# A change to a kernel

A Trainium2 kernel in raw Bass. Each change is traced through the code before it is run; then its result is given, and at the end why.

## The inputs

From the reference program:

~~~python
kernel_name = 'mk_metaformer_d4_conv_nchw256_r4_406051'
~~~

The reference program's inputs, by name, type and shape:

~~~text
x: float32 [8, 64, 16, 16]
L0_conv_Wq: float32 [64, 64]
L0_conv_bq: float32 [64]
L0_conv_Wk: float32 [64, 64]
L0_conv_bk: float32 [64]
L0_conv_Wv: float32 [128, 64]
L0_conv_bv: float32 [128]
L0_conv_Wf: float32 [64, 64]
L0_conv_bf: float32 [64]
L0_conv_bn_gamma: float32 [64]
L0_conv_bn_beta: float32 [64]
L0_conv_bn_mean: float32 [64]
L0_conv_bn_var: float32 [64]
L0_ffn_router_w: float32 [8, 64]
L0_ffn_w1: float32 [8, 64, 64]
L0_ffn_b1: float32 [8, 64]
L0_ffn_w2: float32 [8, 64, 64]
L0_ffn_b2: float32 [8, 64]
L1_conv_qkv_w: float32 [192, 64]
L1_conv_qkv_b: float32 [192]
L1_conv_fc_w: float32 [4, 4]
L1_conv_fc_b: float32 [4]
L1_conv_ln_g: float32 [16]
L1_conv_ln_b: float32 [16]
L1_conv_proj_w: float32 [64, 64]
L1_conv_proj_b: float32 [64]
L1_ffn_gate_w: float32 [64, 16]
L1_ffn_gate_b: float32 [16]
L1_ffn_w1: float32 [16, 64, 128]
L1_ffn_w2: float32 [16, 64, 128]
L1_ffn_w3: float32 [16, 128, 64]
L2_conv_phi_w: float32 [24, 256]
L2_conv_phi_b: float32 [24]
L2_conv_rms_w: float32 [256]
L2_conv_alpha_pre: float32 [1]
L2_conv_alpha_post: float32 [1]
L2_conv_alpha_res: float32 [1]
L2_conv_conv_w: float32 [64, 64, 3, 3]
L2_conv_conv_b: float32 [64]
L2_ffn_router_w: float32 [8, 64]
L2_ffn_w1: float32 [8, 64, 64]
L2_ffn_b1: float32 [8, 64]
L2_ffn_w2: float32 [8, 64, 64]
L2_ffn_b2: float32 [8, 64]
L3_conv_codebook: float32 [256, 64]
L3_ffn_gate_w: float32 [64, 8]
L3_ffn_gate_b: float32 [8]
L3_ffn_W1: float32 [8, 64, 128]
L3_ffn_b1: float32 [8, 128]
L3_ffn_W2: float32 [8, 128, 64]
L3_ffn_b2: float32 [8, 64]
~~~

## The kernel

This version passes the check below. Parts that the changes do not touch are left out, as marked.

~~~python
import concourse.bass as bass
from concourse import mybir
from contextlib import ExitStack
B, C, H, W = 8, 64, 16, 16
P = 128
NT = B * H * W // P
HALF = NT // 2
NPIX = H * W
DILS = (1, 2, 4, 8)
PADX = 8
CODES = 256
EPS_C, EPS_T = 1e-6, 1e-5
# ... lines 13 to 16 left out
       dict(E=16, D2=128, act="silu", skip=False, norm=True, swiglu=True),
       dict(E=8, D2=64, act="gelu", skip=True, norm=True, swiglu=False),
       dict(E=8, D2=128, act="gelu", skip=False, norm=False, swiglu=False)]
PACKS = {
# ... lines 21 to 30 left out
    "l2": [("samebatch", P, P), ("phi", 64, 96), ("rms", 64, 4), ("phib", P, 24), ("alpha", P, 24),
# ... lines 32 to 62 stand in the diff
    at, where = 0, {}
    for name, rows, cols in spec:
        where[name] = (at, rows, cols)
        at += cols
    return where, at
def metaformer(nc: bass.Bass, dram, codebook, out):
# ... lines 69 to 71 left out
    AX = mybir.AxisListType.X
    ctx = ExitStack()
    with ctx:
        def sb(name, shape, dt=fp32):
            return ctx.enter_context(nc.sbuf_tensor(name, shape, dt))
        def sem(name):
            return ctx.enter_context(nc.semaphore(name))
        packs, K = {}, {}
        kvx_mem = sb("kvx_mem", [P, 3 * (NT + 2 * PADX) * 2 * C])
        staged_at = NT * 256
        for pk, spec in PACKS.items():
# ... lines 83 to 90 left out
        where, width = pack_columns(HALF_PACK)
        packs["half"] = sb("pack_half", [P, width], fp16)[:, :]
        for name, (at, rows, cols) in where.items():
            K[name] = packs["half"][0:rows, at:at + cols]
        at, _, cols = where["sel0"]
        K["sel0_rows"] = packs["half"][0:P, at:at + cols]
        at, _, cols = where["sel3"]
        K["sel3_rows"] = packs["half"][0:P, at:at + cols]
        WH, WL = {}, {}
        for _, name in SPLIT + [("", "mix"), ("", "projs")]:
# ... lines 101 to 105 left out
        base = sb("base", [P, NT, C])
# ... lines 107 to 112 stand in the diff
        veps = sb("veps", [P, 64])
# ... lines 114 to 143 left out
        stk = q1
# ... lines 145 to 187 left out
        rm = [sb(f"rm{i}", [P, NT]) for i in range(6)]
# ... lines 189 to 191 left out
        DEPTH = 8
# ... lines 193 to 195 left out
        gw = kvx_mem[:, ring:2 * ring].rearrange("p (a c) -> p a c", a=DEPTH)
# ... lines 197 to 201 left out
        psum = ctx.enter_context(nc.psum_tensor("psum", [P, 8 * 512], fp32))
# ... lines 203 to 209 stand in the diff
            "h_out act_out cb_out weighted out_added pair_weighed last_weighed pair_folded routed b2_both acc_copied acc_T skip_added unit_high unit_low_vec unit_low_pool second_out acc_in "
# ... lines 211 to 213 left out
            "ce_ready conv_out cb_sq norm_out norm_set z_squared zz_ready norm_rows_set cb_rows_in iota_set onehot_ready onehot_T onehot_in picked dot_out nd_ready max_ready idx_ready gathered0 gathered1 gathered2 gathered3 stored").split()}
# ... lines 215 to 221 stand in the diff
            return chunks * sum(units[a] for a in SPREAD if a < m)
        def added_before(m):
            return chunks * sum(units[a] for a in DIRECT if a < m)
        def low_on_pool(m, k):
            return MOE[m]["swiglu"] or k % 2 == 1
# ... lines 227 to 232 stand in the diff
        LOGIT_ORDER = [(r, i) for r in (1, 0, 2) for i in range(4)]
# ... lines 234 to 238 left out
        PITCH = (NT + PADX) * C
# ... lines 240 to 252 left out
        @block.sync
# ... lines 254 to 260 stand in the diff
            sp.dma_start(phisum[64:128, :], phisum[0:64, :]).then_inc(S["phis_copied"], 16)
            for c in range(chunks):
                sp.wait_ge(S["out_added"], added_before(3) + (2 * units[3] if c < 2 else 4 * units[3] - 3 + c))
# ... lines 264 to 274 left out
            def weight_lows(names):
                for name in names:
                    pool.wait_ge(S["weight_high"], HIGHS.index(name) + 1)
                    cols = K[name].shape[1]
                    pool.wait_ge(S["weight_scaled"], POOL_LOWS.index(name) + 1)
                    for at in range(0, cols, SPLIT_COLS):
                        part = slice(at, min(at + SPLIT_COLS, cols))
                        last = nc.gpsimd.tensor_tensor(WL[name][:, part], K[name][:, part], WH[name][:, part],
                                                       ALU.subtract)
                    last.then_inc(S["weight_low_pool"], 1)
# ... lines 285 to 299 left out
            nc.gpsimd.tensor_tensor(center[:, :], center[:, :], K["ident"], ALU.add).then_inc(S["center_set"], 1)
            nc.gpsimd.tensor_scalar(negid, K["ident"], -1 / WSCALE, 1.0, ALU.mult, ALU.mult)\
# ... lines 302 to 333 left out
            nc.gpsimd.tensor_tensor(cb2, K["cbT"], K["cbT"], ALU.mult).then_inc(S["cb_sq"], 1)
# ... lines 335 to 344 left out
        def _(act):
# ... lines 346 to 353 left out
            def split(name, between=None):
                src = {"stk": stk, "fln": fx}.get(name, xn)
                for c in range(2 if name in AFTER_MOE else 0, chunks):
                    high(name, c, src)
                if between:
                    between()
                if name in TRN:
                    act.wait_ge(S["halves_T"], 2 * TRN.index(name) + 1)
                    nc.scalar.activation(xs[:, 0:1024], bank[6][:, :].bitcast(fp16), ACT.Copy)\
                        .then_inc(S["chan_act"], 1)
            def copy_out(m, c):
                done = SPREAD.index(m) * chunks + c
                act.wait_ge(S["second_out"], first_unit[m] + units[m] * (c + 1))
                if done >= 2:
# ... lines 368 to 373 stand in the diff
                    .then_inc(S["res_chan"], 1)
# ... lines 375 to 377 left out
            def tanhs(m):
# ... lines 379 to 385 stand in the diff
                E = cfg["E"]
# ... lines 387 to 396 left out
                N = chunks * units[m]
                if m == 3:
                    for k in range(0, N, 2):
                        n = first_unit[m] + k
                        q, e, c = last_unit(k)
                        act.wait_ge(S["h_out"], n + 2)
                        if n >= DEPTH:
                            act.wait_ge(S["second_out"], n - DEPTH + 2)
# ... lines 405 to 421 stand in the diff
                                .then_inc(S["comb_act"], 1)
# ... lines 423 to 433 left out
                for k in range(N + LAG + 1):
# ... lines 435 to 441 left out
                    if k < N:
# ... lines 443 to 449 stand in the diff
                        act.wait_ge(S["weighted"], n + 1)
                        nc.scalar.activation(gh[:, n % DEPTH, :], gw[:, n % DEPTH, :], ACT.Copy)\
                            .then_inc(S["unit_high"], 1)
            def weight_high(name):
                act.wait_ge(loaded[PACK_OF[name]], 16)
                nc.scalar.activation(WH[name], K[name], ACT.Copy, scale=WSCALE).then_inc(S["weight_high"], 1)
            def low_pieces_in(first, last):
                for n in range(first, last):
                    name, piece, where = LOW_PIECES[n]
                    act.wait_ge(S["low_difference"], n + 1)
                    nc.scalar.activation(WL[name][:, piece], bank[where][:, :], ACT.Copy, scale=WSCALE)\
                        .then_inc(S["weight_low_act"], 1)
# ... lines 462 to 469 left out
            nc.scalar.activation(wc[:, :], bank[5][:, 0:256], ACT.Copy).then_inc(S["wc_in"], 1)
            act.wait_ge(S["x_T"], 2)
# ... lines 472 to 504 stand in the diff
# ... lines 505 to 516 left out
            for h in range(2):
                act.wait_ge(S["cent_ready"], h + 1)
# ... lines 519 to 525 stand in the diff
                act.wait_ge(S["stack_T"], x + 1)
                nc.scalar.activation(stack[:, :, x, :], bank[2 + x % 4][:, 0:3 * P].rearrange("p (r t) -> p r t", r=3),
                                     ACT.Copy).then_inc(S["stack_act"], 1)
# ... lines 529 to 538 left out
            for h in range(2):
                act.wait_ge(S["bias_scaled"], 1)
# ... lines 541 to 547 stand in the diff
# ... lines 548 to 557 left out
            for q in range(len(PICK_PAIRS)):
# ... lines 559 to 565 stand in the diff
# ... lines 566 to 571 left out
            def bc(ap, n):
                return ap.unsqueeze(len(ap.shape)).broadcast_to(list(ap.shape) + [n])
            def row(ap, n):
                return ap.unsqueeze(1).broadcast_to([ap.shape[0], n] + list(ap.shape[1:]))
# ... lines 576 to 583 left out
                V.scalar_tensor_tensor(part, tmp, ROOT_A, tmp, ALU.add, ALU.mult).then_inc(S["vec_step"], 1)
# ... lines 585 to 587 left out
            def rsqrt(dst, src, n, bits=None, part=None):
                if bits is None:
                    bits, part = seed[:, 0:n], step_part[:, 0:n]
                seq(V.tensor_scalar(dst.bitcast(i32), src.bitcast(i32), -0.5, float(ROOT_SEED), ALU.mult, ALU.add))
# ... lines 592 to 598 stand in the diff
                src = {"stk": stk, "fln": fx}.get(name, xn)
                for c in range(2 if name in AFTER_MOE else 0, chunks):
                    low(name, c, src)
# ... lines 602 to 607 stand in the diff
# ... lines 608 to 626 left out
                V.tensor_tensor(gap[:, t], st[:, :, 1], st[:, :, 4], ALU.subtract).then_inc(S["vec_step"], 1)
# ... lines 628 to 637 left out
                V.scalar_tensor_tensor(part, tmp, ROOT_A, tmp, ALU.add, ALU.mult).then_inc(S["vec_step"], 1)
# ... lines 639 to 647 left out
            def early_norm(step):
# ... lines 649 to 676 left out
                elif step < 19:
                    x = slice(4 * (step - 17), 4 * (step - 17) + 4)
                    last = V.scalar_tensor_tensor(xn[:, x, :], bc(mean[:, x], C), -0.5, res[:, x, :], ALU.mult, ALU.add)
# ... lines 680 to 689 left out
            def ln(s, src, eps):
# ... lines 691 to 693 left out
# ... lines 694 to 700 stand in the diff
                dve.wait_ge(S["vec_step"], steps[0] - 1)
# ... lines 702 to 709 stand in the diff
                for (_, Ex, _, _, _), d in zip(A, D):
# ... lines 711 to 715 left out
                for (_, Ex, _, _, _), d in zip(A, D):
                    last = V.scalar_tensor_tensor(Ex, Ex, 1 / WSCALE, bc(d[2], E), ALU.mult, ALU.mult)
# ... lines 718 to 723 left out
            def routing(m):
# ... lines 725 to 728 left out
                A = [[a[:, t, 0:E] for a in (rl, rp, rk, o1, o2)] for t in halves]
                D = [[a[:, t] for a in rm] for t in halves]
                if m == 0:
# ... lines 732 to 755 stand in the diff
                    alternate(V.scalar_tensor_tensor(Kk, L, 0.0, rank, ALU.is_equal, ALU.mult))
# ... lines 757 to 836 left out
            def turned_units(m):
# ... lines 838 to 848 left out
                def add_skip(c):
                    t = slice(4 * c, 4 * c + 4)
                    V.tensor_tensor(res[:, t, :], res[:, t, :], xn[:, t, :], ALU.add).then_inc(S["skip_added"], 1)
                for k in range(N):
# ... lines 853 to 859 stand in the diff
# ... lines 860 to 1002 left out
                    last = V.tensor_tensor(mix[q, :], mix[q, :], K["ident"][q, 64 * h:64 * h + 64], ALU.add)
# ... lines 1004 to 1026 left out
                V.tensor_copy(phisum[0:64, 24:88], K["ident"][0:64, 0:64])
# ... lines 1028 to 1034 left out
            def weight_lows(names):
                for name in names:
                    dve.wait_ge(S["weight_high"], HIGHS.index(name) + 1)
                    V.scalar_tensor_tensor(WL[name], K[name], WSCALE, WH[name], ALU.mult, ALU.subtract)\
                        .then_inc(S["weight_low_vec"], 1)
# ... lines 1040 to 1093 left out
            for j in range(4):
                if j % 2 == 0:
                    dve.wait_ge(S["gexp_ready"], j + 2)
                    seq(V.reciprocal(small[:, 12 + j:14 + j], small[:, 8 + j:10 + j]))
# ... lines 1098 to 1104 stand in the diff
                t = slice(8 * j, 8 * j + 8)
# ... lines 1106 to 1108 left out
                tile_stats(res, 8 * j, 8 * j + 8, signal=(j == 1))
# ... lines 1110 to 1116 stand in the diff
                project_in(n)
# ... lines 1118 to 1214 left out
                V.tensor_tensor(f3[:, q, :], f3[:, q, :], bc(rstd[:, q], 16), ALU.mult).then_inc(S["src_ready"], 1)
# ... lines 1216 to 1296 left out
            for c in range(chunks):
                for n in (2 * c, 2 * c + 1):
# ... lines 1299 to 1306 left out
                    last = V.tensor_tensor(res[:, t, :], res[:, t, :], codes, ALU.add)
                seq(last)
# ... lines 1309 to 1315 stand in the diff
            T = nc.tensor
            ident = K["ident"]
            def transposed(name):
                for j in range(2):
                    if name in AFTER_MOE:
# ... lines 1321 to 1330 stand in the diff
            def project(dst, x, name):
                T.matmul(dst, xs[:, P * x:P * x + P], WH[name], start=True, stop=False)
# ... lines 1333 to 1339 stand in the diff
            def split_weights(name):
                if name in POOL_LOWS:
                    pe.wait_ge(S["weight_low_pool"], POOL_LOWS.index(name) + 1)
                elif name in TENSOR_LOWS:
                    pe.wait_ge(S["weight_low_act"], len(LOW_PIECES))
                else:
                    pe.wait_ge(S["weight_low_vec"], VEC_LOWS.index(name) + 1)
# ... lines 1347 to 1368 left out
            def moe(m):
                cfg = MOE[m]
                E, U = cfg["E"], units[m]
                N = chunks * U
                n0 = first_unit[m]
                ahead = 0 if cfg["swiglu"] else 1
                early_units = 2 if cfg["swiglu"] else 4
# ... lines 1376 to 1397 stand in the diff
                        pe.wait_ge(S["weighted"], n - 1)
                    T.matmul(bank[4 + k % 2][:, :], K["sel0_rows"][:, P * un:P * un + P], cT[:, 512 * c:512 * c + 512],
                             start=True, stop=True).then_inc(S["cb_out"], 1)
                def second(k):
# ... lines 1402 to 1405 left out
                    if k >= 8 and k % 2 == 0:
                        pe.wait_ge(S["out_added"], added_before(m) + k - 6)
                    if m == 3 and k % 2 == 0:
# ... lines 1409 to 1423 stand in the diff
                                              skip_group_check=True)
                    mm.then_inc(S["second_out"], 1)
                def tile_pairs(ap):
                    return ap.rearrange("p (u h k) -> p h u k", h=2, k=P)
                def turned_second(k):
                    n, c, un = n0 + k, k // U, k % U
                    acc = bank[6 + c % 2]
                    if un == 0:
                        if SPREAD.index(m) * chunks + c >= 2:
                            pe.wait_ge(S["acc_in"], SPREAD.index(m) * chunks + c - 1)
                        for b in range(2):
                            for h in range(2):
                                T.matmul(acc[64 * h:64 * h + 64, 0:256], b2s[:, b, :],
                                         tile_pairs(cT[:, 512 * c:512 * c + 512])[:, h],
                                         start=(b == 0), stop=False, skip_group_check=True)
# ... lines 1439 to 1445 stand in the diff
                    done = SPREAD.index(m) * chunks + c
                    pe.wait_ge(S["acc_copied"], done + 1)
                    for u in range(2):
# ... lines 1449 to 1465 stand in the diff
                    keep_warm(2)
# ... lines 1467 to 1469 left out
                if m in SPREAD:
# ... lines 1471 to 1479 left out
                    pe.wait_ge(S["comb_vec"], SPREAD.index(m) + 1)
                    pe.wait_ge(S["b2_ready"], SPREAD.index(m) + 1)
                if m == 3:
# ... lines 1483 to 1490 stand in the diff
                    return
# ... lines 1492 to 1524 left out
            def warm_on_zeros(n, unused):
                for _ in range(n):
                    T.matmul(bank[unused][:, :], cT[:, 0:P], cT[:, 0:512], start=True, stop=True)
# ... lines 1528 to 1540 left out
            def whole_weights(n):
                name, piece, where = LOW_PIECES[n]
                pe.wait_ge(loaded[PACK_OF[name]], 16)
                T.matmul(bank[where][:, :], ident, K[name][:, piece], start=True, stop=False)
            def low_differences(first, last, highs_only=False):
                for n in range(first, last):
                    if not highs_only:
                        whole_weights(n)
                    name, piece, where = LOW_PIECES[n]
                    pe.wait_ge(S["weight_high"], HIGHS.index(name) + 1)
                    T.matmul(bank[where][:, :], negid, WH[name][:, piece], start=False, stop=True)\
                        .then_inc(S["low_difference"], 1)
# ... lines 1553 to 1562 left out
# ... lines 1563 to 1575 stand in the diff
                for e in range(2):
                    for h in range(2):
                        tt = 2 * (2 * j + e) + h
                        for a in range(2):
                            q = slice(64 * h + 32 * a, 64 * h + 32 * a + 32)
                            mm = T.matmul(bank[4][q, 64 * j:64 * j + 64], qkv[:, tt, 64 + 32 * a:96 + 32 * a],
# ... lines 1582 to 1588 stand in the diff
# ... lines 1589 to 1592 left out
# ... lines 1593 to 1611 stand in the diff
# ... lines 1612 to 1615 left out
            for j in range(2):
# ... lines 1617 to 1622 left out
# ... lines 1623 to 1634 stand in the diff
# ... lines 1635 to 1666 left out
            for name, weight, done in (("stk", "mix", "mix_out"), ("fln", "projs", "proj_out")):
# ... lines 1668 to 1674 left out
# ... lines 1675 to 1682 stand in the diff
# ... lines 1683 to 1710 left out
# ... lines 1711 to 1717 stand in the diff
                pool_tile(x)
            conv_tile(0)
# ... lines 1720 to 1726 stand in the diff
# ... lines 1727 to 1744 left out
# ... lines 1745 to 1752 stand in the diff
# ... lines 1753 to 1774 left out
            for q in range(len(PICK_PAIRS)):
# ... lines 1776 to 1785 left out
                for i in (2 * q, 2 * q + 1):
                    for a in range(2):
# ... lines 1788 to 1795 stand in the diff
# ... lines 1796 to 1854 left out
    for name, E, per, size in (("sel0", 8, 2, 1.0), ("sel3", 8, 1, 1.0)):
# ... lines 1856 to 1858 left out
        where, width = pack_columns(spec)
        a = np.zeros((P, width), dtype)
        for name, (at, rows, cols) in where.items():
# ... lines 1862 to 1865 left out
    for pk, spec in PACKS.items():
# ... lines 1867 to 1877 left out
~~~

## The check

Each version is built for the chip and then run in the instruction-level simulator with its race detector on. The run must end, and the outputs must be finite and agree with the reference within bounds. A version can fail by a data race, a semaphore race, a deadlock, NaN or inf, wrong values, a read of memory that it has not written, or a refusal by the build. The simulator fills memory that was never written with NaN and refuses most reads of bytes that still belong to an earlier tile. The race detector takes semaphore waits and drains, with what follows from them, as order. Queue order serves between TensorE's matmuls and transposes, except in the row-tile case below; on another engine it does not order a compute instruction's write after an earlier compute instruction's read, whatever the distance. It also counts as data races, when nothing orders them, two engines on one PSUM bank and 32-partition quadrant, reads included; two matmuls from different row tiles of one tiling mode into one bank and quadrant; and two Pool instructions in which different Q7 cores both read or both write the same 16 partitions, the cores being counted from each operand's start partition. A wait on an engine's compute instruction covers its earlier compute instructions. Most reads of SBUF or PSUM bytes last written under another tensor's name are refused, padding included.

## Change 1, to the kernel above

~~~diff
--- before.py
+++ after.py
@@ -32,31 +32,28 @@
            ("convw", P, 576), ("convb", P, 64), ("cbT", P, CODES), ("first64", P, 1)],
     "w2": [("w2_0", P, 256), ("w2_2", P, 256)],
     "m0": [("w1_0", P, 512)],
-    "m1": [("w1_1", P, 2048), ("wu_1", P, 2048), ("w2_1", P, 1024)],
+    "m1": [("w1_1", P, 2048), ("wu_1", P, 2048)],
+    "m1b": [("w2_1", P, 1024)],
     "m2": [("w1_2", P, 512)],
-    "m3": [("w1_3", P, 1024), ("w2_3", P, 512)],
+    "m3": [("w1_3", P, 1024)],
+    "m3b": [("w2_3", P, 512)],
 }
 FIRST = P + 256
 PICK_PAIRS = (3, 5, 7)
 PICKED = [2 * n + h for n in PICK_PAIRS for h in range(2)]
 IN_ROUTING = 5
-STAGED = ("m0", "m1", "m2", "m3")
+STAGED = ("m1b", "m3b")
 WSCALE = 64.0
 CSCALE = 16.0
 SPREAD = [0, 2]
 DIRECT = [1, 3]
-SPLIT = [("r", "rw0"), ("m0", "w1_0"), ("r", "rw1"), ("m1", "w1_1"),
-         ("m1", "wu_1"), ("m1", "w2_1"), ("l2", "convw"), ("r", "rw2"), ("m2", "w1_2"), ("l2", "cbT"),
-         ("r", "rw3"), ("m3", "w1_3"), ("m3", "w2_3")]
+SPLIT = [("m1b", "w2_1"), ("m3b", "w2_3"), ("l2", "convw"), ("l2", "cbT")]
 SPLIT_COLS = 512
 PACK_OF = {name: pk for pk, name in SPLIT}
-HIGHS = ["w1_1", "wu_1", "w2_1", "w1_3", "rw0", "w1_0", "rw1", "rw2", "w1_2", "rw3", "w2_3",
-         "convw", "cbT"]
+HIGHS = ["w2_1", "w2_3", "convw", "cbT"]
 POOL_LOWS = ["convw", "cbT"]
-LOW_PIECES = [(name, slice(512 * n, 512 * n + 512), where)
-              for name, wheres in (("w1_1", (6, 7, 0, 1)), ("wu_1", (0, 1, 4, 5)), ("w2_1", (4, 5)), ("w1_3", (6, 7)))
-              for n, where in enumerate(wheres)]
-TENSOR_LOWS = ["w1_1", "wu_1", "w2_1", "w1_3"]
+LOW_PIECES = [("w2_1", slice(0, 512), 4), ("w2_1", slice(512, 1024), 5)]
+TENSOR_LOWS = ["w2_1"]
 VEC_LOWS = [name for name in HIGHS if name not in POOL_LOWS + TENSOR_LOWS]
 HALF_PACK = [("identh", P, P), ("rowshift", P, 3 * P), ("sel0", 16, 4 * P), ("sel3", 16, 8 * P)]
 def pack_columns(spec):
@@ -107,6 +104,7 @@
         xn = sb("xn", [P, NT, C])
         xt = sb("xt", [P, NT, 2, C], fp16)
         xs = sb("xs", [P, NT * P], fp16)
+        xc = xs[:, :].bitcast(fp32)
         bst = sb("bst", [P, NT, 6])
         mean = sb("mean", [P, NT])
         gap = sb("gap", [P, NT])
@@ -203,7 +201,7 @@
         bank = [psum[:, 512 * i:512 * i + 512] for i in range(8)]
         loaded = {pk: sem("loaded_" + pk) for pk in packs}
         S = {n: sem(n) for n in (
-            "x_half c0_first vec_step src_ready high_ready low_ready halves_T chan_act chan_vec weight_scaled weight_high weight_low_pool weight_low_vec weight_low_act low_difference "
+            "tokens_T tokens_act tokens_vec x_half c0_first vec_step src_ready high_ready low_ready halves_T chan_act chan_vec weight_scaled weight_high weight_low_pool weight_low_vec weight_low_act low_difference "
             "consts_set ones_set negid_set mask4_set center_set centred wc_in x_T x_chan wq_centred wq_in res_T res_chan qkv_out qkv_in sq_ready qk_normed q_T q_chan kv_out kv_sq "
             "norm_begun kvn_out heads_ready gate_out gmax_ready gexp_ready gated wf_in wf_out "
             "logits_out sub_ready second_max tanh_ready exp_ready comb_ready comb_T comb_act comb_vec b2_ready "
@@ -215,7 +213,9 @@
         block = ctx.enter_context(nc.Block())
         chunks = 4
         SPL = ["ln1", "stk", "fln", "ln3", "ln4", "ln5", "ln6", "ln7"]
-        TRN = [x for x in SPL if x != "ln4"]
+        HALVED = ["stk", "fln", "ln4", "ln6"]
+        TRN = [x for x in HALVED if x != "ln4"]
+        WHOLE = ["ln1", "ln3", "ln5", "ln7"]
         units = [m["E"] * m["D2"] // P for m in MOE]
         first_unit = [chunks * sum(units[:m]) for m in range(4)]
         def spreads(m):
@@ -227,6 +227,10 @@
         def lows(m, k, pool):
             before = sum(low_on_pool(a, b) == pool for a in DIRECT if a < m for b in range(chunks * units[a]))
             return before + sum(low_on_pool(m, b) == pool for b in range(k + 1))
+        def rows_of(h):
+            return slice(64 * h, 64 * h + 64)
+        def slot(n, at, cols):
+            return psum[:, 1024 * (n % 2):1024 * (n % 2) + 1024].rearrange("p (h r) -> p h r", h=2)[:, :, at:at + cols]
         def last_unit(k):
             return k // 16, k % 16 // 2, 2 * (k // 16) + k % 2
         AFTER_MOE = ("ln2", "ln4", "ln6")
@@ -254,7 +258,7 @@
         def _(sp):
             sp.dma_start(packs["x"][:, 0:HALF * C], dram["x"][:, 0:HALF * C]).then_inc(S["x_half"], 16)
             sp.dma_start(packs["x"][:, HALF * C:NT * C], dram["x"][:, HALF * C:NT * C]).then_inc(loaded["x"], 16)
-            for pk in ("r", "m1", "l2", "m3"):
+            for pk in ("r", "m1b", "l2", "m1", "m3b", "m3"):
                 sp.dma_start(packs[pk], dram[pk]).then_inc(loaded[pk], 16)
             sp.dma_start(cb_rows[:, :, :], codebook.rearrange("(a p) c -> p a c", p=P)).then_inc(S["cb_rows_in"], 16)
             sp.wait_ge(S["phis_ready"], 1)
@@ -368,6 +372,9 @@
                     act.wait_ge(S["acc_T"], done - 1)
                 nc.scalar.activation(acc_out[:, c % 2, :], bank[6 + c % 2][:, 0:256], ACT.Copy)\
                     .then_inc(S["acc_copied"], 1)
+            def tokens_in(name):
+                act.wait_ge(S["tokens_T"], 2 * WHOLE.index(name) + 1)
+                nc.scalar.activation(xc[:, 0:512], bank[6], ACT.Copy).then_inc(S["tokens_act"], 1)
             def channels_in(half, where):
                 act.wait_ge(S["res_T"], half + 1)
                 nc.scalar.activation(x_channels[:, 512 * half:512 * half + 512], bank[where][:, :], ACT.Copy)\
@@ -379,7 +386,7 @@
                 for h in range(2):
                     act.wait_ge(S["second_max"], 2 * m + h + 1)
                     t = slice(HALF * h, HALF * h + HALF)
-                    nc.scalar.activation(rm[1][:, t], rm[3][:, t], ACT.Tanh, scale=0.5 if m == 1 else 0.5 / WSCALE)\
+                    nc.scalar.activation(rm[1][:, t], rm[3][:, t], ACT.Tanh, scale=0.5)\
                         .then_inc(S["tanh_ready"], 1)
             def moe(m):
                 cfg = MOE[m]
@@ -405,17 +412,18 @@
                         for dst, done in ((g, "act_out"), (gh, "unit_high")):
                             nc.scalar.activation(dst[:, n % DEPTH:n % DEPTH + 2, :].rearrange("p a c -> p (a c)"),
                                                  psum[:, 512 * (k % 4):512 * (k % 4) + 1024], ACT.Gelu,
-                                                 bias=K["b1_3"][:, e:e + 1], scale=1 / WSCALE).then_inc(S[done], 2)
+                                                 bias=K["b1_3"][:, e:e + 1]).then_inc(S[done], 2)
                     return
                 if m in SPREAD:
                     for k in range(N):
                         n = first_unit[m] + k
-                        act.wait_ge(S["h_out"], n + 1)
+                        act.wait_ge(S["h_out"], n - k % 2 + 2)
                         if n >= DEPTH:
                             act.wait_ge(S["second_out"], n - DEPTH + 1)
-                        nc.scalar.activation(g[:, n % DEPTH, :], bank[k % 4][:, :], ACT.Gelu,
-                                             bias=K[f"b1_{m}"][:, k % units[m]:k % units[m] + 1],
-                                             scale=1 / WSCALE).then_inc(S["act_out"], 1)
+                        nc.scalar.activation(g[:, n % DEPTH, :].rearrange("p (h r) -> p h r", h=2),
+                                             slot(k // 2, 256 * (k % 2), 256), ACT.Gelu,
+                                             bias=K[f"b1_{m}"][:, k % units[m]:k % units[m] + 1])\
+                            .then_inc(S["act_out"], 1)
                         if k == 3:
                             act.wait_ge(S["comb_T"], 2 * SPREAD.index(m) + 1)
                             nc.scalar.activation(cT[0:2 * E, 0:1024], bank[4][0:2 * E, :].bitcast(fp16), ACT.Copy)\
@@ -443,7 +451,8 @@
                         act.wait_ge(S["h_out"], n + 1)
                         if n >= DEPTH:
                             act.wait_ge(S["second_out"], n - DEPTH + 1)
-                        nc.scalar.activation(g[:, n % DEPTH, :], bank[k % 2][:, :], ACT.Silu, scale=1 / WSCALE)\
+                        nc.scalar.activation(g[:, n % DEPTH, :].rearrange("p (h r) -> p h r", h=2), slot(k, 0, 256),
+                                             ACT.Silu)\
                             .then_inc(S["act_out"], 1)
                     if HIGH_LAG <= k < N + HIGH_LAG:
                         n -= HIGH_LAG
@@ -472,33 +481,24 @@
             nc.scalar.activation(x_channels[:, 512:1024], bank[7][:, :], ACT.Copy).then_inc(S["x_chan"], 1)
             for n in range(8):
                 square(n)
-            for name in HIGHS[0:2]:
-                weight_high(name)
-            low_pieces_in(0, 4)
-            for name in HIGHS[2:4]:
-                weight_high(name)
+            weight_high("w2_1")
             for j in range(2):
                 act.wait_ge(S["q_T"], j + 1)
                 nc.scalar.activation(qC[:, 4 * j:4 * j + 4, :], bank[6 + j][:, :], ACT.Copy)\
                     .then_inc(S["q_chan"], 1)
-            low_pieces_in(4, 5)
-            weight_high(HIGHS[4])
-            low_pieces_in(5, 6)
-            for name in HIGHS[5:11]:
-                weight_high(name)
+            weight_high("w2_3")
             for j in range(4):
                 if j % 2 == 0:
                     act.wait_ge(S["gmax_ready"], j // 2 + 1)
                 nc.scalar.activation(eg[:, j, :], bank[2 + j // 2][:, 256 * (j % 2):256 * (j % 2) + 256], ACT.Exp,
                                      bias=small[:, 4 + j:5 + j], scale=1.0 / 128,
                                      accum_out=small[:, 8 + j:9 + j]).then_inc(S["gexp_ready"], 1)
-            low_pieces_in(6, 8)
-            for name in HIGHS[11:]:
-                weight_high(name)
+            weight_high("convw")
+            weight_high("cbT")
             act.wait_ge(S["wq_centred"], 1)
             nc.scalar.activation(K["qkvw"], bank[0][:, 0:192], ACT.Copy).then_inc(S["wq_in"], 1)
-            low_pieces_in(8, 12)
-            split("ln1")
+            low_pieces_in(0, 2)
+            tokens_in("ln1")
             act.wait_ge(loaded["r"], 16)
             act.wait_ge(S["weight_low_vec"], len(VEC_LOWS))
             moe(0)
@@ -519,7 +519,7 @@
                 nc.scalar.activation(fq[:, 8 * h:8 * h + 8, :], fx[:, 8 * h:8 * h + 8, :], ACT.Square)\
                     .then_inc(S["fsq_ready"], 1)
             split("fln")
-            split("ln3")
+            tokens_in("ln3")
             moe(1)
             load_table(ACT.Exp)
             def stack_in(x):
@@ -541,7 +541,7 @@
                 act.wait_ge(S["conv_out"], h + 1)
                 nc.scalar.activation(base[:, 8 * h:8 * h + 8, :], bank[h][:, :].rearrange("p (t c) -> p t c", c=C), ACT.Copy,
                                      scale=sc[:, 5:6]).then_inc(S["conv_scaled"], 1)
-            split("ln5")
+            tokens_in("ln5")
             moe(2)
             def squares(h):
                 nc.scalar.activation(fq[:, 8 * h:8 * h + 8, :], xn[:, 8 * h:8 * h + 8, :], ACT.Square)\
@@ -559,7 +559,7 @@
                 act.wait_ge(S["onehot_T"], q + 1)
                 nc.scalar.activation(onehot_codes[:, 2 * q:2 * q + 2, :].rearrange("p i n -> p (i n)"), bank[4][:, :],
                                      ACT.Copy).then_inc(S["onehot_in"], 1)
-            split("ln7")
+            tokens_in("ln7")
             moe(3)
         @block.vector
         def _(dve):
@@ -592,7 +592,7 @@
                 root_from(dst, src, ROOT_SCALE, bits.bitcast(fp32), part)
             def low(name, c, src=xn):
                 t = slice(4 * c, 4 * c + 4)
-                dve.wait_ge(S["high_ready"], chunks * SPL.index(name) + c + 1)
+                dve.wait_ge(S["high_ready"], chunks * HALVED.index(name) + c + 1)
                 V.tensor_tensor(xt[:, t, 1, :], src[:, t, :], xt[:, t, 0, :], ALU.subtract)\
                     .then_inc(S["low_ready"], 1)
             def split(name):
@@ -602,6 +602,9 @@
                 if name in TRN:
                     dve.wait_ge(S["halves_T"], 2 * TRN.index(name) + 2)
                     V.tensor_copy(xs[:, 1024:2048], bank[7][:, :].bitcast(fp16)).then_inc(S["chan_vec"], 1)
+            def tokens_in(name):
+                dve.wait_ge(S["tokens_T"], 2 * WHOLE.index(name) + 2)
+                V.tensor_copy(xc[:, 512:1024], bank[7]).then_inc(S["tokens_vec"], 1)
             def tile_stats(src, x0, x1, signal=False):
                 for x in range(x0, x1):
                     last = V.bn_stats(bst[:, x, :], src[:, x, :])
@@ -694,7 +697,10 @@
                 scaled(x0, NT)
                 if s == 6:
                     code_distance(0)
-                split(f"ln{s}")
+                if f"ln{s}" in WHOLE:
+                    tokens_in(f"ln{s}")
+                else:
+                    split(f"ln{s}")
             def alternate(ins):
                 steps[0] += 1
                 ins.then_inc(S["vec_step"], 1)
@@ -702,8 +708,8 @@
             def gate_unit(k):
                 n = first_unit[1] + k
                 dve.wait_ge(S["act_out"], n + 1)
-                V.scalar_tensor_tensor(gw[:, n % DEPTH, :], g[:, n % DEPTH, :], CSCALE / WSCALE, bank[2 + k % 2][:, :],
-                                       ALU.mult, ALU.mult).then_inc(S["weighted"], 1)
+                V.scalar_tensor_tensor(gw[:, n % DEPTH, :].rearrange("p (h r) -> p h r", h=2), g[:, n % DEPTH, :].rearrange("p (h r) -> p h r", h=2), CSCALE,
+                                       slot(k, 256, 256), ALU.mult, ALU.mult).then_inc(S["weighted"], 1)
             def total_gates(A, D, E):
                 for _, _, _, O1, O2 in A:
                     alternate(V.tensor_tensor(O1, O1, O2, ALU.add))
@@ -732,24 +738,28 @@
                     phi_sums()
                     last_bias()
                 dve.wait_ge(S["logits_out"], m + 1)
-                logits = bank[5][:, 0:NT * E].rearrange("p (t e) -> p t e", e=E)
-                sources = [logits[:, t, :] if m in SPREAD else A[h][0] for h, t in enumerate(halves)]
-                for (L, _, _, _, _), t in zip(A, halves):
+                logits = psum[:, 4 * 512:6 * 512].rearrange("p (h r) -> p h r", h=2)[:, :, 0:HALF * E]\
+                    .rearrange("p h (n e) -> p n h e", e=E)
+                def by_pairs(ap):
+                    names = "p (n h) e -> p n h e" if len(ap.shape) == 3 else "p (n h) -> p n h"
+                    return ap.rearrange(names, h=2)
+                sources = [logits[:, HALF // 2 * h:HALF // 2 * (h + 1)] if m in SPREAD else A[h][0] for h in range(2)]
+                for h, (L, _, _, _, _) in enumerate(A):
                     if m in SPREAD:
                         continue
-                    if f"gb{m}" in K:
-                        alternate(V.scalar_tensor_tensor(L, logits[:, t, :], 1 / WSCALE, row(K[f"gb{m}"], HALF),
-                                                         ALU.mult, ALU.add))
-                    else:
-                        alternate(V.tensor_scalar_mul(L, logits[:, t, :], 1 / WSCALE))
+                    biases = K[f"gb{m}"].unsqueeze(1).unsqueeze(1).broadcast_to([P, HALF // 2, 2, E])
+                    alternate(V.tensor_tensor(by_pairs(L), logits[:, HALF // 2 * h:HALF // 2 * (h + 1)], biases, ALU.add))
                 for source, d in zip(sources, D):
-                    alternate(V.tensor_reduce(d[0], source, AX, ALU.max))
+                    alternate(V.tensor_reduce(by_pairs(d[0]) if m in SPREAD else d[0], source, AX, ALU.max))
                 for h, ((L, _, _, _, _), source, d) in enumerate(zip(A, sources, D)):
                     if m == 3:
                         dve.wait_ge(S["vec_step"], steps[0] - 1 + h)
                         V.tensor_tensor(L, source, bc(d[0], E), ALU.subtract).then_inc(S["sub_ready"], 1)
                     else:
-                        alternate(V.tensor_tensor(L, source, bc(d[0], E), ALU.subtract))
+                        if m in SPREAD:
+                            alternate(V.tensor_tensor(by_pairs(L), source, bc(by_pairs(d[0]), E), ALU.subtract))
+                        else:
+                            alternate(V.tensor_tensor(L, source, bc(d[0], E), ALU.subtract))
                 for h, (L, _, Kk, _, _) in enumerate(A):
                     if m == 3:
                         dve.wait_ge(S["sub_ready"], h + 1)
@@ -853,7 +863,9 @@
                     n = first_unit[m] + k
                     dve.wait_ge(S["act_out"], n + 1)
                     dve.wait_ge(S["cb_out"], spreads(m) + k + 1)
-                    V.tensor_tensor(gw[:, n % DEPTH, :], g[:, n % DEPTH, :], bank[4 + k % 2][:, :], ALU.mult)\
+                    V.tensor_tensor(gw[:, n % DEPTH, :].rearrange("p (h u k) -> p h u k", h=2, u=2),
+                                    g[:, n % DEPTH, :].rearrange("p (h u k) -> p h u k", h=2, u=2),
+                                    bank[4 + k % 2].rearrange("p (u h k) -> p h u k", h=2, u=2), ALU.mult)\
                         .then_inc(S["weighted"], 1)
                     if k == 1:
                         add_skip(0)
@@ -1098,7 +1110,7 @@
                 V.scalar_tensor_tensor(qkg[:, j, :], bank[j // 2][:, 256 * (j % 2):256 * (j % 2) + 256],
                                        small[:, 12 + j:13 + j], eg[:, j, :], ALU.mult, ALU.mult)\
                     .then_inc(S["gated"], 1)
-            weight_lows(["rw0", "w1_0", "rw1", "rw2", "w1_2", "rw3", "w2_3"])
+            weight_lows(["w2_3"])
             dve.wait_ge(loaded["c1"], 16)
             xR = K["xR"].rearrange("p (t c) -> p t c", c=C)
             for j in range(2):
@@ -1110,7 +1122,7 @@
             norm_factor(0, NT, EPS_T, res)
             scaled(0, NT)
             dve.wait_ge(loaded["r"], 16)
-            split("ln1")
+            tokens_in("ln1")
             moe(0)
             tile_stats(res, HALF, NT, signal=True)
             for n in range(1, 4):
@@ -1309,7 +1321,7 @@
                 tile_stats(res, 4 * c, 4 * c + 4, signal=(c == 3))
             norm_factor(0, NT, EPS_T, res)
             scaled(0, NT)
-            split("ln7")
+            tokens_in("ln7")
             moe(3)
         @block.tensor
         def _(pe):
@@ -1321,10 +1333,18 @@
                         pe.wait_ge(S["acc_in"], chunks * SPREAD.index(AFTER_MOE.index(name)) + 3 + j)
                     for x in range(8):
                         if x % 4 == 0:
-                            pe.wait_ge(S["low_ready"], chunks * SPL.index(name) + 2 * j + x // 4 + 1)
+                            pe.wait_ge(S["low_ready"], chunks * HALVED.index(name) + 2 * j + x // 4 + 1)
                         mm = T.transpose(bank[6 + j][:, :].bitcast(fp16)[:, P * x:P * x + P],
                                          xt[:, 8 * j + x, :, :].rearrange("p a c -> p (a c)"), K["identh"])
                     mm.then_inc(S["halves_T"], 1)
+            def tokens_turned(name):
+                for j in range(2):
+                    for i in range(4):
+                        t = 8 * j + 2 * i
+                        if i % 2 == 0:
+                            pe.wait_ge(S["src_ready"], chunks * SPL.index(name) + 2 * j + i // 2 + 1)
+                        mm = T.transpose(bank[6 + j][:, P * i:P * i + P], xn[:, t:t + 2, :], ident)
+                    mm.then_inc(S["tokens_T"], 1)
             def chan_ready(name):
                 pe.wait_ge(S["chan_act"], TRN.index(name) + 1)
                 pe.wait_ge(S["chan_vec"], TRN.index(name) + 1)
@@ -1333,7 +1353,7 @@
                 return T.matmul(dst, xs[:, P * x:P * x + P], WL[name], start=False, stop=True)
             def keep_warm(n, unused=7):
                 for _ in range(n):
-                    T.matmul(bank[unused][:, :], xs[:, 0:P], xs[:, 0:512], start=True, stop=True)
+                    T.matmul(bank[unused][:, :], WH["w2_1"][:, 0:P], WH["w2_1"][:, 0:512], start=True, stop=True)
             def warm_for_norm(s, n):
                 pe.wait_ge(S["norm_begun"], s + 1)
                 keep_warm(n, unused=5 if s == 6 else 2)
@@ -1376,22 +1396,25 @@
                 before_spread, spread_ahead = 8, 6
                 def first(k):
                     n, c, un = n0 + k, k // U, k % U
-                    if m == 3:
-                        _, un, c = last_unit(k)
-                    hb = 2 if cfg["swiglu"] else 4
-                    if k >= hb:
-                        if m == 3:
-                            pe.wait_ge(S["unit_high"], added_before(3) + k - hb + 1)
-                        else:
-                            pe.wait_ge(S["act_out"], n - hb + 1)
-                    if cfg["swiglu"] and k >= 2:
+                    if m == 1 and k >= 2:
                         pe.wait_ge(S["weighted"], n - 1)
-                    x = xs[:, 512 * c:512 * c + 512]
-                    names = [(f"w1_{m}", bank[k % hb])] + ([("wu_1", bank[2 + k % 2])] if cfg["swiglu"] else [])
-                    for name, dst in names:
-                        T.matmul(dst[:, :], WH[name][:, P * un:P * un + P], x, start=True, stop=False)
-                        mm = T.matmul(dst[:, :], WL[name][:, P * un:P * un + P], x, start=False, stop=True)
+                    if m in SPREAD and k >= 4:
+                        pe.wait_ge(S["act_out"], n - k % 2 - 2)
+                    w = slice(P * un, P * un + P)
+                    for name, at in ((f"w1_{m}", 0 if m == 1 else 256 * (k % 2)),) + ((("wu_1", 256),) if m == 1 else ()):
+                        for h in range(2):
+                            mm = T.matmul(bank[2 * ((k if m == 1 else k // 2) % 2) + h][:, at:at + 256],
+                                          K[name][rows_of(h), w], xc[rows_of(h), 256 * c:256 * c + 256],
+                                          start=True, stop=True, skip_group_check=True)
                     mm.then_inc(S["h_out"], 1)
+                def first_pair(k):
+                    q, un, _ = last_unit(k)
+                    if k >= 4:
+                        pe.wait_ge(S["unit_high"], added_before(3) + k - 2)
+                    for h in range(2):
+                        mm = T.matmul(bank[2 * (k // 2 % 2) + h], K["w1_3"][rows_of(h), P * un:P * un + P],
+                                      xc[rows_of(h), 512 * q:512 * q + 512], start=True, stop=True)
+                    mm.then_inc(S["h_out"], 2)
                 def spread(k):
                     n, c, un = n0 + k, k // U, k % U
                     if k >= 2:
@@ -1409,15 +1432,22 @@
                         T.matmul(out_bank, K["sel3_rows"][:, P * un:P * un + P],
                                  b2both[:, :].unsqueeze(1).broadcast_to([P, 8, 64]),
                                  start=True, stop=False, skip_group_check=True)
-                    pe.wait_ge(S["unit_high"], added_before(m) + k + 1)
+                    pe.wait_ge(S["unit_high"], added_before(m) + (k if m == 1 else k - k % 2 + 1) + 1)
                     for part, a in ((gh, 0), (gl, 1)):
-                        if a == 1:
-                            on_pool = low_on_pool(m, k)
-                            pe.wait_ge(S["unit_low_pool" if on_pool else "unit_low_vec"], lows(m, k, on_pool))
+                        if a == 1 and m == 1:
+                            pe.wait_ge(S["unit_low_pool"], lows(m, k, True))
+                        elif a == 1:
+                            pe.wait_ge(S["unit_low_vec"], lows(m, k - k % 2, False))
+                            pe.wait_ge(S["unit_low_pool"], lows(m, k - k % 2 + 1, True))
                         for t in range(4):
+                            u, h = t // 2, t % 2
+                            if m == 1:
+                                where, col = n % DEPTH, 256 * h + P * u
+                            else:
+                                where, col = (n - k % 2) % DEPTH + h, 256 * (k % 2) + P * u
                             for b, w in ((0, WH), (1, WL)):
                                 mm = T.matmul(out_bank[:, at + 64 * t:at + 64 * t + 64],
-                                              part[:, n % DEPTH, P * t:P * t + P],
+                                              part[:, where, col:col + P],
                                               w[f"w2_{m}"][:, 64 * un:64 * un + 64],
                                               start=(m == 1 and k % 2 == 0 and t == 0 and a == 0 and b == 0),
                                               stop=(a == 1),
@@ -1439,7 +1469,7 @@
                     pe.wait_ge(S["weighted"], n + 1)
                     for h in range(2):
                         mm = T.matmul(acc[64 * h:64 * h + 64, 0:256], K[f"w2_{m}"][:, 64 * un:64 * un + 64],
-                                      tile_pairs(gw[:, n % DEPTH, :])[:, h], start=False, stop=(un == U - 1),
+                                      gw[:, n % DEPTH, 256 * h:256 * h + 256], start=False, stop=(un == U - 1),
                                       skip_group_check=True)
                     mm.then_inc(S["second_out"], 1)
                 def turn_back(c):
@@ -1449,17 +1479,25 @@
                         mm = T.transpose(bank[6 + c % 2][:, 256 + P * u:256 + P * u + P],
                                          acc_out[:, c % 2, P * u:P * u + P], ident)
                     mm.then_inc(S["acc_T"], 1)
-                chan_ready(f"ln{2 * m + 1}")
+                pe.wait_ge(S["tokens_act"], m + 1)
+                pe.wait_ge(S["tokens_vec"], m + 1)
                 if m in DIRECT:
                     split_weights(f"w2_{m}")
                 else:
-                    split_weights(f"w1_{m}")
                     pe.wait_ge(loaded["w2"], 16)
-                for x in range(NT):
-                    mm = project(bank[5][:, E * x:E * x + E], x, f"rw{m}")
+                pe.wait_ge(loaded["r"], 16)
+                pe.wait_ge(loaded[f"m{m}"], 16)
+                for n in range(HALF):
+                    for h in range(2):
+                        mm = T.matmul(bank[4 + h][:, E * n:E * n + E], xc[rows_of(h), P * n:P * n + P],
+                                      K[f"rw{m}"][rows_of(h), :], start=True, stop=True, skip_group_check=True)
                 mm.then_inc(S["logits_out"], 1)
-                for k in range(early_units):
-                    first(k)
+                if m == 3:
+                    first_pair(0)
+                    first_pair(2)
+                else:
+                    for k in range(early_units):
+                        first(k)
                 if m == 3:
                     keep_warm(12)
                 elif m == 1:
@@ -1483,8 +1521,7 @@
                     pe.wait_ge(S["b2_both"], 1)
                     for k in range(0, N + 2, 2):
                         if k + 4 < N:
-                            first(k + 4)
-                            first(k + 5)
+                            first_pair(k + 4)
                         if k >= 2:
                             second(k - 2)
                             second(k - 1)
@@ -1563,13 +1600,8 @@
             pe.wait_ge(loaded["half"], 16)
             pe.wait_ge(S["x_chan"], 2)
             pe.wait_ge(S["negid_set"], 1)
-            for n in range(4):
-                if n == 2:
-                    pe.wait_ge(S["qkv_in"], 7)
-                whole_weights(n)
-            warm_on_zeros(7, 5)
-            low_differences(0, 4, highs_only=True)
-            warm_on_zeros(5, 5)
+            pe.wait_ge(S["qkv_in"], 8)
+            warm_on_zeros(16, 5)
             for j in range(4):
                 if j % 2 == 0:
                     pe.wait_ge(S["qk_normed"], j // 2 + 1)
@@ -1582,7 +1614,6 @@
                                           qkv[:, tt, 128 + 64 * a:192 + 64 * a], start=(j == 0 and e == 0),
                                           stop=(j == 3 and e == 1), skip_group_check=True)
             mm.then_inc(S["kv_out"], 1)
-            pe.wait_ge(S["weight_low_act"], 2)
             for i in range(HALF):
                 if i % 4 == 0:
                     pe.wait_ge(S["qk_normed"], 3 + i // 4)
@@ -1593,19 +1624,14 @@
             pe.wait_ge(S["kv_sq"], 1)
             pe.wait_ge(loaded["c0"], 16)
             T.matmul(bank[2][:, 0:64], K["headmean"], kvs[:, :], start=True, stop=True).then_inc(S["kvn_out"], 1)
-            pe.wait_ge(S["weight_low_act"], 4)
-            low_differences(4, 6)
             pe.wait_ge(S["q_chan"], 2)
             for n, (bd, b0) in enumerate(((bdg, 2), (bdc, 0))):
                 pe.wait_ge(S["heads_ready"], n + 1)
-                if n == 1:
-                    pe.wait_ge(S["weight_low_act"], 6)
                 for j in range(4):
                     mm = T.matmul(bank[b0 + j // 2][:, 256 * (j % 2):256 * (j % 2) + 256], bd[:, j, :, :].rearrange("p a c -> p (a c)"),
                                   qC[:, 2 * j:2 * j + 2, :], start=True, stop=True)
                     if j % 2 == 1:
                         mm.then_inc(S["gate_out"], 1)
-            low_differences(6, 8)
             pe.wait_ge(S["wf_in"], 1)
             pe.wait_ge(S["ones_set"], 1)
             for j in range(2):
@@ -1623,12 +1649,11 @@
                 mm.then_inc(S["wf_out"], 1)
             pe.wait_ge(loaded["l1"], 16)
             T.matmul(bank[0][:, 0:192], center, K["qkvw"], start=True, stop=True).then_inc(S["wq_centred"], 1)
-            pe.wait_ge(S["weight_low_act"], 8)
-            low_differences(8, 12)
+            low_differences(0, 2)
             pe.wait_ge(S["norm_begun"], 2)
-            warm_on_zeros(16, 2)
+            warm_on_zeros(12, 2)
             pe.wait_ge(S["weight_low_act"], len(LOW_PIECES))
-            transposed("ln1")
+            tokens_turned("ln1")
             moe(0)
             residual_transposed(1, 6)
             for n in range(3, 7):
@@ -1675,8 +1700,8 @@
                 for x in range(NT):
                     mm = project(bank[x // 8][:, 64 * (x % 8):64 * (x % 8) + 64], x, weight)
                 mm.then_inc(S[done], 1)
-            warm_for_norm(3, 20)
-            transposed("ln3")
+            warm_for_norm(3, 15)
+            tokens_turned("ln3")
             moe(1)
             def pool_tile(x):
                 mm = T.matmul(bank[6][:, 0:P], xt[:, x, :, :].rearrange("p a c -> p (a c)"), sameb[:, :],
@@ -1711,7 +1736,7 @@
             for h in range(2):
                 T.matmul(bank[h][:, :], zrow[:, 0:P], zrow[:, :], start=True, stop=False, skip_group_check=True)
             split_weights("convw")
-            pe.wait_ge(S["low_ready"], chunks * SPL.index("ln4") + 2)
+            pe.wait_ge(S["low_ready"], chunks * HALVED.index("ln4") + 2)
             for x in range(6):
                 stack_tile(x)
             for x in range(HALF):
@@ -1720,7 +1745,7 @@
             conv_tile(1)
             for x in range(HALF, NT):
                 if x % 4 == 0:
-                    pe.wait_ge(S["low_ready"], chunks * SPL.index("ln4") + x // 4 + 1)
+                    pe.wait_ge(S["low_ready"], chunks * HALVED.index("ln4") + x // 4 + 1)
                 pool_tile(x)
             stack_tile(6)
             stack_tile(7)
@@ -1745,8 +1770,8 @@
             base_parts(lambda h: cbs[:, :].unsqueeze(1).broadcast_to([P, 8, 64]))
             pe.wait_ge(S["conv_scaled"], 2)
             base_parts(lambda h: base[:, 8 * h:8 * h + 8, :], last=True).then_inc(S["base_out"], 1)
-            warm_for_norm(5, 18)
-            transposed("ln5")
+            warm_for_norm(5, 13)
+            tokens_turned("ln5")
             moe(2)
             def minus_norm(x):
                 T.matmul(bank[x // 2 % 4][:, 256 * (x % 2):256 * (x % 2) + 256], minus[:, :], code_norm[:, :],
@@ -1788,8 +1813,8 @@
                         mm = T.matmul(bank[5 + q][:, C * (i % 2):C * (i % 2) + C], onehot_codes[:, i, P * a:P * a + P],
                                       cb_rows[:, a, :], start=(a == 0), stop=(a == 1))
                 mm.then_inc(S["picked"], 1)
-            warm_for_norm(7, 16)
-            transposed("ln7")
+            warm_for_norm(7, 11)
+            tokens_turned("ln7")
             moe(3)
 def kernel(**inputs):
     import numpy as np
~~~

### Trace

1. Hunks in order.
- Packs: m1 and m3 split into m1b and m3b; STAGED, SPLIT, HIGHS, LOW_PIECES and TENSOR_LOWS shrink.
- `xc` is an fp32 view of `xs`. New semaphores in `S` are tokens_T, tokens_act and tokens_vec. HALVED, WHOLE, `rows_of` and `slot` are new.
- Load order on sync changes.
- Scalar: `tokens_in`, tanh scale 0.5, Gelu/Silu without 1/WSCALE and through `slot`, fewer weight highs and low pieces.
- Vector: high_ready counting, `tokens_in`, gate scale CSCALE, logits from banks 4 and 5 in pair order, permuted spread multiply, shorter weight_lows.
- Tensor: `tokens_turned`, K=64 row-tiled first matmuls and logits, `first_pair`, new slots in `second` and `turned_second`, removed low pieces and waits, warm operand WH["w2_1"].

2. Layout of xc. A transpose of `xn[:, t:t+2, :]` with t=8j+2i puts tile t's channels on rows 0-63 and tile t+1's on rows 64-127, at column 128*(4j+i). Data and `ident` are fp32 and so is the bank. xs has 2048 fp16 columns, so xc has 1024 fp32: bank 6 fills 0:512, bank 7 fills 512:1024. xc and xs are one tensor, so no name changes hands.

3. Are the weights present on rows 64-127? The old contraction used 128 rows made of fp16 high and low halves of the same 64 channels, so the weight pack must already repeat W on both halves. `K[name][rows_of(h), w]` therefore matches at partition 0 and at 64. fp32 weights are unscaled, which fits dropping 1/WSCALE in Gelu, Silu, tanh and logits. Gate: CSCALE/WSCALE becomes CSCALE. The gate factor 1/WSCALE in total_gates still serves the scaled w2_3.

4. Row tiles. h=0 and h=1 run concurrently and may not share a bank. m=1: bank 2*(k%2)+h; spread: 2*(k//2%2)+h; m=3: the same by pair; logits: 4+h. Each bank sees one row tile within the mode. Every such matmul has start and stop both true, so the bank-wide bit clearing harms nothing.

5. Spread reuse. k=0,1 use banks 0,1 in column halves; k=2,3 use banks 2,3. Scalar at k=0 waits h_out n0+2, so it never reads a bank still being written. first(4) and first(5) wait act_out n0+2, both units of pair 0 read. first(6) and first(7) wait n0+4, and scalar gives that before it blocks on comb_T at k==3. The old first(7) asked n0+4 too, so eight firsts before the spread demand no more. For N=16, first(15) waits n0+12, while pair 12,13 sits in banks 0,1 and pair 14,15 in 2,3. The steady loop is left out; an even unit now needs its partner issued, with four early units ahead.

6. m=1 reuse. first(k) for k>=2 waits only weighted n-1. Does that cover scalar's Silu read? gate_unit waits act_out n+1 before incrementing, so it follows. Vector reads columns 256:512 of the same banks only after that wait, so scalar and vector do not meet in a bank.

7. m=3. first_pair(0) writes banks 0,1 and first_pair(2) banks 2,3; scalar reads `psum[:, 512*(k%4):...+1024]` with k even: equal. h_out rises by 2, and scalar waits n+2. first_pair(4) waits unit_high base+2, set after the second Gelu read of pair 0. Last k=N-2 waits N-4, pair N-4 not needed since pair N-6 owned the banks.

8. second, m=3: slot h holds tiles 8q+2v+h; column 256*(k%2)+128u gives v=2(k%2)+u, tile 8q+4(k%2)+2u+h = 4c+t. Right. Both slots of the pair are needed: unit_high waits k+2 for even k, vector lows cover the even unit and pool lows the odd one. Slot reuse waits second_out n-DEPTH+2, the whole old pair. For m=1, column 256h+128u gives 4c+2u+h. Right.

9. Spread product: g is (h u k), cT is natural (u h k), and the bank is read as p h u k. turned_second then takes `256 * h`, the columns tile_pairs formerly chose. Bias still uses tile_pairs. Agreement.

10. Routing. logits view is [P,8,2,E]; half h takes n=4h..4h+3, tiles 8h..8h+7; by_pairs of L and of d[0] gives [P,4,2,E] and [P,4,2]. Max over E writes [P,4,2]. Three free dims fit the 3-D patterns the Trainium skill gives under DVE scalar operands. alternate's distance of two still spans L0, L1, max0, max1. `K[f"gb{m}"]` is now unconditional for m=1 and 3; whether both exist is in left-out pack lines. The removed else branch leaves this open.

11. Is bank 4 free at logits? tensor waits tokens_act and tokens_vec m+1, which cover every earlier scalar and vector read, such as stack_act or onehot_in. Afterwards, comb_T in bank 4 needs routing finished. For m=3 the out bank and the exp placement are left out; unit_high comes from scalar, whose exp waits sub_ready after the logits read if it stands first. m=1's second needs `weighted` from vector.

12. Banks 6,7 and xn. Tokens_turned waits src_ready at chunks*SPL.index+2j+i//2+1, the tiles it reads. Vector waits tokens_T 2i+2, so later xn writes follow the transposes; xc overwrites also follow earlier matmuls.

13. Counters: HALVED order is execution order stk, fln, ln4, ln6; low's wait and tensor's wait both use it. HIGHS order equals scalar's calls; VEC_LOWS is ["w2_3"], length 1; LOW_PIECES length 2, both incremented before use.

14. Removed waits: weight_low_act 2, 4, 6 and 8 guarded banks 6,7,0,1,4,5 holding pieces that are gone. q_T's banks were freed by x_chan 2, banks 0,1 by qkv_in 8. Does qkv_in reach 8? Sixteen tiles of 256 columns at two per step make eight, and scalar squares eight parts. Pieces in 4,5 come after kv_sq and heads_ready, so bank 4's readers are done.

15. Staging and warming: w2_1's whole matmul reads staged bytes before scalar's low copy, and vector writes gw only later. WH["w2_1"] is written before keep_warm. Space: fp32 columns replace two fp16 copies, so none is added.

16. Weighing: no fault followed from printed lines. The riskiest access is the two-bank logits area in bank 4, closed on entry by `pe.wait_ge(S["tokens_act"], m + 1)` and its vector twin; open remainders are gb presence and the m=3 output bank. The forecast is a pass.

Verdict before the run: it passes the check (chance of passing: 72 in 100).

### Result

The version passed the check. It also gave the right result on a Trainium2 chip.

## Why change 1 passed

A near version produced NaN or inf:

~~~text
NonfiniteError: xs has 235 nan elements, 1.434326171875%
~~~

From that version to this one:

~~~diff
--- before.py
+++ after.py
@@ -1354,5 +1354,5 @@
             def keep_warm(n, unused=7):
                 for _ in range(n):
-                    T.matmul(bank[unused][:, :], xs[:, 0:P], xs[:, 0:512], start=True, stop=True)
+                    T.matmul(bank[unused][:, :], WH["w2_1"][:, 0:P], WH["w2_1"][:, 0:512], start=True, stop=True)
             def warm_for_norm(s, n):
                 pe.wait_ge(S["norm_begun"], s + 1)
~~~

`xs` is an fp16 tensor, and this change makes it hold fp32 tokens as well: `xc = xs[:, :].bitcast(fp32)`, filled by `tokens_in` on scalar and vector. A later reader that still takes `xs` as fp16 sees the halves of fp32 words, and the low half of an fp32 word can be any bit pattern, fp16 NaN and inf patterns included. `keep_warm` was such a reader. Its product is thrown away, so finite data of any kind would do, but the simulator checks the operand. The near version kept `xs[:, 0:P]` and `xs[:, 0:512]` there and stopped with "xs has 235 nan elements, 1.434326171875%". Recounted, 235 of 128 × 128 elements is 1.434326171875%, the size of the stationary slice `xs[:, 0:P]`; likely that operand is the one named.

The passing line reads `WH["w2_1"]` instead, an fp16 tensor that `weight_high("w2_1")` writes, so its bytes are true fp16 numbers. `moe` for m == 3 calls `keep_warm(12)` straight after the fp32 work, and `warm_for_norm` calls it between blocks. The other printed fp16 readers of `xs`, through `project`, serve stk and fln, after `split` has rewritten it; `split` rewrites it for ln6 too, whose readers are in left-out lines. The rule comes from the message; the type change is in the code.

The trace in hindsight. The forecast was right, but no step asked who still reads `xs` as fp16 once it holds fp32 words; step 15 only noted "WH["w2_1"] is written before keep_warm". Step 2 treated the shared tensor as a matter of names alone.

Recounted and true: step 5, "The old first(7) asked n0+4 too": the old line waited `n - hb + 1` with hb 4, which is n0+4 for k=7, and the same step's "first(6) and first(7) wait n0+4" is also sound, so the count stands. Step 7, "pair N-4 not needed since pair N-6 owned the banks": for k=N-2 the banks belong to pair N-6, and the wait is N-4, so this holds too.

Steps 3, 10, 11 and 14 rested on left-out lines; the result settles weight rows, `gb` entries and bank order for the simulator.

To carry over. When a buffer is given a second element type by a bitcast, list every remaining reader under the old type, warming matmuls with discarded results included, and check what bits each one finds.
